# A change to a kernel

A Trainium2 kernel in raw Bass. Each change is traced through the code before it is run; then its result is given, and at the end why.

## The inputs

From the reference program:

~~~python
kernel_name = 'mk_flamingo_gated_d2_seqx_r8_eb0f34'
~~~

The reference program's inputs, by name, type and shape:

~~~text
x: float32 [64, 64, 256]
ctx_1024: float32 [64, 64, 128]
fside_BxSx2_0: float32 [64, 64, 2]
mask_BxS2_bf1: bool [64, 64]
g_xattn: float32 [2]
g_ffn: float32 [2]
L0_xattn_Wq: float32 [256, 256]
L0_xattn_Wkv: float32 [128, 512]
L0_xattn_Wout: float32 [256, 256]
L0_xattn_bout: float32 [256]
L0_ffn_router_weight: float32 [8, 256]
L0_ffn_gate_up_proj: float32 [8, 352, 256]
L0_ffn_down_proj: float32 [8, 256, 176]
L0_ffn_sh_gate_w: float32 [704, 256]
L0_ffn_sh_up_w: float32 [704, 256]
L0_ffn_sh_down_w: float32 [256, 704]
L0_ffn_shared_gate_w: float32 [1, 256]
L1_xattn_Wq: float32 [256, 2048]
L1_xattn_Wk: float32 [128, 1024]
L1_xattn_Wv: float32 [128, 1024]
L1_xattn_Wo: float32 [2048, 256]
L1_ffn_Wg1: float32 [8, 256]
L1_ffn_Wg2: float32 [8, 8]
L1_ffn_Wup: float32 [8, 128, 256]
L1_ffn_bup: float32 [8, 128]
L1_ffn_Wdown: float32 [8, 256, 128]
L1_ffn_bdown: float32 [8, 256]
~~~

## The kernel

This version passes the check below. Parts that the changes do not touch are left out, as marked.

~~~python
import concourse.bass as bass
from concourse import mybir
from contextlib import ExitStack
import numpy as np
F32 = mybir.dt.float32
FR = mybir.dt.float32r
I32 = mybir.dt.int32
U32 = mybir.dt.uint32
U8 = mybir.dt.uint8
ALU = mybir.AluOpType
ACT = mybir.ActivationFunctionType
AX_X = mybir.AxisListType.X
P = 128
ds = bass.ds
B, S, D = 64, 64, 256
CD = 128
T = B * S
NT = T // P
KT = D // P
H0, HD0 = 32, 8
HG = 4
H1, G1 = 16, 8
# ... lines 23 to 33 left out
START = 4
NA = 16
NF = 8
FT = NT // NF
# ... lines 38 to 40 left out
TOP = 2
NJ = TOP * NT + E - 1
# ... lines 43 to 71 left out
    def done(self, ins):
        ins.then_inc(self.sem, 1)
        self.n += 1
        return self.value()
# ... lines 76 to 79 left out
    def wait(self, value=None):
        self.eng.wait_ge(self.sem, self.value() if value is None else value)
def build(nc, a, out):
    with ExitStack() as ctx:
# ... lines 84 to 87 left out
        class Region:
            def __init__(self, at):
                self.at = self.last = at
            def take(self, name, *shape, dtype=F32, over=False):
                n = int(np.prod(shape))
                at = self.last if over else self.at
                t = nc.alloc_sbuf_tensor_at(name, [P, n], dtype, offset=FIRST + 4 * at)
                self.last, self.at = at, max(self.at, at + -(-n // 8) * 8)
                assert self.at <= WORDS, (name, self.at, WORDS)
                v = t[:, :]
                if len(shape) == 1:
                    return v
                names = "abcdef"[:len(shape)]
                return v.rearrange(f"p ({' '.join(names)}) -> p {' '.join(names)}",
                                   **{k: m for k, m in zip(names, shape)})
            def split(self, name, *shape):
                raw = self.take(name + "_raw", *shape)
                lo = self.take(name + "_lo", *shape, dtype=FR, over=True)
                return self.take(name + "_hi", *shape, dtype=FR), lo, raw
            def halves(self, name, *shape):
                return self.take(name + "_hi", *shape, dtype=FR), self.take(name + "_lo", *shape, dtype=FR)
# ... lines 109 to 126 left out
        wts = keep.take("wts", TOP, NT)
# ... lines 128 to 140 left out
        m_hi, m_lo = w1.halves("m", H1, KT, P)
        n_hi, n_lo = w1.halves("n", H1, D)
# ... lines 143 to 146 left out
        mrow = w1.take("mrow", 4 * S, dtype=FR)
        ones_raw = w1.take("ones_raw", P)
        ones = w1.take("ones", P, dtype=FR)
# ... lines 150 to 213 left out
        early = r.at
# ... lines 215 to 228 left out
        f0["own"] = r.take("f0_own", TOP, NT, E)
        assert r.at <= wide + W0N + DOWN0 + SHARED * D
        r = Region(local)
        xg = [r.take(f"xg{n}", D) for n in range(NX)]
        ys = [r.take(f"ys{n}", D) for n in range(NY)]
        r = Region(local + 2 * FT * D)
        xgh, xgl = zip(*(r.halves(f"xg_T{n}", KT, P) for n in range(2)))
        hgh, hgl = zip(*(r.halves(f"hg_T{n}", 2, P) for n in range(2)))
        assert r.at <= local + 2 * FT * D + 2 * KT * FT * P
        r = Region(early)
        q1_raw = r.take("q1_raw", H1, D)
        k1_raw = r.take("k1_raw", G1, CD)
        v1_raw = r.take("v1_raw", G1, CD)
        assert r.at <= f0_end
        r = Region(local + TOP * D)
        o1_raw = r.take("o1_raw", H1, D)
        assert r.at <= early
        r = Region(local)
        xn_b = r.take("xn_b", 2, D)
        yg = xn_b
        xh_b, xl_b = r.halves("xT_b", KT, 2 * P)
        qT = r.take("qT", 4, H1, S)
# ... lines 251 to 257 stand in the diff
        bank = [ctx.enter_context(nc.psum_tensor(f"bank{n}", [P, 512], F32)) for n in range(8)]
        tab = {k: nc.dram_tensor(f"{k}_table", (16, NT * S), F32).ap() for k in ("cos", "sin")}
        biases = nc.dram_tensor("mask_biases", (1, B * S), F32).ap()
        xs_dram = nc.dram_tensor("sorted_x", (ROWS, D), F32).ap()
        ys_dram = nc.dram_tensor("sorted_y", (NJ * P, D), F32).ap()
        names = """x0_loaded x1_loaded x2_loaded x3_loaded const_loaded w0x_loaded w0f_loaded tables_stored tables_loaded
# ... lines 264 to 267 left out
        sel0_loaded sel1_loaded sel1_cast sel_cleared bd_cleared w1_loaded o1_loaded m_psum m_copied n_psum n_copied w0_split w1_split rw_split
        mask_ready biases_stored valid_psum
        b_xn_ready b_xnT_psum b_xh_ready b_xl_ready b_ctx_loaded b_cx_loaded b_q_psum b_q_ready b_cxh b_cxl b_scores b_centred
        b_exp b_recip b_probs b_pT_psum b_pTh b_pTl b_o_psum b_oTh b_oTl b_y_psum b_resid b_mrow
# ... lines 272 to 276 left out
        x_stored0 x_stored1 x_stored2 y_gathered c_added""".split()
# ... lines 278 to 294 left out
        def start(eng, name):
            for n in started[name].split():
                for ph in ("f1",) if n.startswith("f_") else (None,):
                    eng.sem_inc(s[n if ph is None else ph + n[1:]], START)
# ... lines 299 to 302 left out
        def _(sp):
            sp.sem_inc(s["w0f_loaded"], 16)
# ... lines 305 to 323 left out
            for k, dst in (("cos", cosT), ("sin", sinT)):
                for b in range(2):
                    sp.dma_start(dst[64 * b:64 * b + 64, :, :].rearrange("p t c -> p (t c)"),
                                 tab[k][8 * b:8 * b + 8, :].unsqueeze(0).broadcast_to([8, 8, NT * S])).then_inc(
                        s["tables_loaded"], 16)
            sp.wait_ge(s["zeros_ready"], 3)
            with sp.Fori(0, NA) as i:
                sp.wait_ge(s["a_v_psum"], START + i)
                sp.dma_start(ctxT_a.rearrange("p a b -> p (a b)"), a["ctxT"][:, ds(i * 256, 256)]).then_inc(s["a_ctx_loaded"], 16)
                sp.wait_ge(s["w0f_loaded"], i * 16 + 16)
                sp.dma_start(w0_raw[:, ds(i * (W0N // NA), W0N // NA)], a["w0"][:, ds(i * (W0N // NA), W0N // NA)]).then_inc(
                    s["w0f_loaded"], 16)
                sp.dma_start(xs_dram.rearrange("r d -> (r d)")[ds(i * (ROWS * D // NA), ROWS * D // NA)].rearrange(
                    "(p r c) -> p r c", p=P, c=CLEAR), zeros.unsqueeze(1).broadcast_to([P, REPEAT, CLEAR])).then_inc(s["rows_cleared"], 16)
# ... lines 338 to 351 left out
            def load_rows(j):
# ... lines 353 to 355 left out
                sp.dma_start(xg[j % NX], xs_dram[ds(row, P), :]).then_inc(s[f"x{j % NX}_loaded"], 16)
            def store_rows(j):
                sp.wait_ge(s["x_y_ready"], j + 1)
                sp.dma_start(ys_dram[j * P:(j + 1) * P, :], ys[j % NY]).then_inc(s[f"x_stored{j % NY}"], 16)
# ... lines 360 to 369 left out
            for n in range(2):
                sp.wait_ge(s[f"rows_moved{n}"], 16 * TOP * FT * NF // 2)
# ... lines 372 to 383 left out
            sp.dma_start(o1_raw.rearrange("p k n -> p (k n)"), a["wo1"]).then_inc(s["o1_loaded"], 16)
            sp.dma_start(w1_raw, a["w1"]).then_inc(s["o1_loaded"], 16)
            sp.wait_ge(s["n_psum"], H1 // 2)
# ... lines 387 to 389 left out
            with sp.Fori(0, NA) as i:
                sp.wait_ge(s["b_scores"], START + i * 4)
                sp.dma_start(ctxT_b.rearrange("p a b -> p (a b)"), a["ctxT"][:, ds(i * 256, 256)]).then_inc(s["b_ctx_loaded"], 16)
                sp.dma_start(mrow_raw[0:1, :], biases[:, ds(i * 256, 256)]).then_inc(s["b_ctx_loaded"], 16)
                sp.wait_ge(s["b_o_psum"], START + i * 8)
                for half in range(2):
                    sp.dma_start(cx_raw[64 * half:64 * half + 64, :, :],
                                 a["ctx"][ds(i * 4, 4), :, :].rearrange("b k c -> k b c")).then_inc(s["b_cx_loaded"], 16)
# ... lines 398 to 403 left out
            with sp.Fori(0, NF) as i:
                sp.wait_ge(s["f1_resid"], START + i + 1)
                sp.dma_start(os_[:, ds(i * FT, FT), :], x[:, ds(i * FT, FT), :]).then_inc(s["out_stored"], 16)
# ... lines 407 to 410 left out
        def _(pe):
            start(pe, "tensor")
            def split3(dst, lhs, rhs, start, stop):
                (lh, ll), (rh, rl) = lhs, rhs
                pe.matmul(dst, lh, rh, start=start, stop=False, skip_group_check=True)
                pe.matmul(dst, ll, rh, start=False, stop=False, skip_group_check=True)
                return pe.matmul(dst, lh, rl, start=False, stop=stop, skip_group_check=True)
# ... lines 418 to 487 left out
            def late(i, t, lag, step, first):
# ... lines 489 to 519 left out
            def ffn(ph, f, chunks, hidden, gate, up, down, rows_last):
# ... lines 521 to 565 left out
                def spread(i, u, c):
# ... lines 567 to 572 left out
                    pe.matmul(bank[4][0:M, :], f["sel"][:, c, 0:M], f["cT"][u],
                              start=True, stop=True, skip_group_check=True).then_inc(s[f"{ph}_cb_psum"], 1)
# ... lines 575 to 726 left out
            def down_x0(j):
# ... lines 728 to 730 left out
                for h in range(2):
                    m = split3(bank[6 + j % 2][:, 0:D], (hgh[j % 2][0:HALF, h, :], hgl[j % 2][0:HALF, h, :]),
                               tuple(w[h][:, ds(held[j], 1), :].rearrange("p a n -> p (a n)") for w in (dn_hi, dn_lo)), h == 0, h == 1)
# ... lines 734 to 739 left out
            for j in range(NJ + 2):
# ... lines 741 to 744 left out
                expert_at(j + 1)
                if j == 1:
                    pe.wait_ge(s["g_resid"], NF)
                if 1 <= j < NJ + 1:
                    turn_h0(j - 1)
                if j >= 2:
# ... lines 751 to 773 stand in the diff
            pe.wait_ge(s["mask_ready"], 3)
            NB = 4
            def turn_x1(i, first=False):
                pe.wait_ge(s["b_xn_ready"], START + i + 1)
                if not first:
                    pe.wait_ge(s["b_pTh"], START + (i - 1) * NB)
                    pe.wait_ge(s["b_pTl"], START + (i - 1) * NB)
                trb = bank[2][:, :].rearrange("p (k t c) -> p k t c", k=KT, t=2)
                for t in range(2):
                    for k in range(KT):
                        m = pe.transpose(trb[:, k, t, :], xn_b[:, t, k * P:(k + 1) * P], ident)
                m.then_inc(s["b_xnT_psum"], 1)
            def queries1(i, c):
# ... lines 787 to 790 left out
                for u in range(2):
                    for k in range(KT):
                        m = split3(bank[6 + c % 2][:, u * 256:(u + 1) * 256], (m_hi[:, 2 * c + u, k, :], m_lo[:, 2 * c + u, k, :]),
                                   (xh_b[:, k, :], xl_b[:, k, :]), u == 0 and k == 0, k == KT - 1)
                m.then_inc(s["b_q_psum"], 1)
            def scores1(i, b):
                if b == 0:
                    pe.wait_ge(s["b_mrow"], START + i + 1)
# ... lines 799 to 806 stand in the diff
                                  ctxT_b[:, b, :], start=False, stop=(g == G1 - 1), skip_group_check=True)
                m.then_inc(s["b_scores"], 1)
            def turn_probs1(i, b, last):
                pe.wait_ge(s["b_probs"], START + i * NB + b + 1)
                pe.wait_ge(s["b_pTh"], START + i * NB + b)
                pe.wait_ge(s["b_pTl"], START + i * NB + b)
# ... lines 813 to 816 left out
                    m = pe.transpose(bank[2][:, j * P:(j + 1) * P],
                                     probs_b[b].rearrange("p g k -> p (g k)")[:, j * P:(j + 1) * P], ident)
                m.then_inc(s["b_pT_psum"], 1)
            def outputs1(i, b):
                pe.wait_ge(s["b_pTh"], START + i * NB + b + 1)
                pe.wait_ge(s["b_pTl"], START + i * NB + b + 1)
# ... lines 823 to 834 stand in the diff
                    pe.wait_ge(s["b_oTl"], START + i * NB * 2 + 4 * t + 4)
                    pe.wait_ge(s["b_resid"], START + i * 2 + t)
                for h in range(8 * half, 8 * half + 8):
                    j, par, u = h // 4, (h // 2) % 2, h % 2
                    m = split3(bank[3][:, 0:D], (oTh[:, t, j, par, u, :], oTl[:, t, j, par, u, :]),
                               (n_hi[:, h, :], n_lo[:, h, :]), h == 0, h == H1 - 1)
# ... lines 841 to 890 left out
        def _(act):
# ... lines 892 to 905 left out
            def xT_copy(i):
                act.wait_ge(s["a_xnT_psum"], START + i + 1)
                act.wait_ge(s["a_q_psum"], START + i)
                act.activation(xnT_a.rearrange("p k t c -> p (k t c)"), bank[7][:, :], ACT.Copy).then_inc(s["a_xnT_ready"], 1)
            def v_copy(i, t, first=False):
# ... lines 911 to 915 left out
                for par in range(2):
                    rows = slice(64 * par, 64 * par + 64)
                    act.activation(v_bd[rows, t, :, :, par, :].rearrange("p j b d -> p b j d"), vb[rows, t],
                                   ACT.Copy).then_inc(s["a_v_ready"], 1)
            def q_copy(i, t, first=False):
# ... lines 921 to 924 left out
                for b in range(2):
                    rows = slice(64 * b, 64 * b + 64)
                    act.activation(q_bd[rows, :, t, b, :], qs_a[rows, :, t, :], ACT.Copy).then_inc(s["a_q_ready"], 1)
            def pT_copy(i, n):
                act.wait_ge(s["a_pT_psum"], START + i * NS + n + 1)
                act.wait_ge(s["a_o_psum"], START + i * NS + n - 1)
                act.activation(pT_a[n % 2].rearrange("p j c -> p (j c)"), bank[2 + n % 2][:, :], ACT.Copy).then_inc(
                    s["a_pT_ready"], 1)
            def own(i, n):
                act.wait_ge(s["a_o_psum"], START + i * NS + n + 1)
                for b in range(2):
                    c = slice(64 * b, 64 * b + 64)
                    act.activation(oT_a[:, n // 4, n % 4, c], bank[4][:, c], ACT.Copy, scale=ownbatch[:, 64 * b:64 * b + 1]).then_inc(
                        s["a_oT_ready"], 1)
            def attend0(i, first=False, last=False):
                for t in range(NS + 5 if last else NS):
# ... lines 941 to 963 left out
                    if t == 5:
                        act.wait_ge(s["w0f_loaded"], i * 16 + 32)
                        act.activation(w0_hi[:, ds(i * WS, WS)], w0_raw[:, ds(i * WS, WS)], ACT.Copy).then_inc(s["w0_hi"], 1)
# ... lines 967 to 970 left out
            def ffn(ph, f, chunks, hidden, gated):
                last = {c: (hidden - c * P if (c + 1) * P > hidden else P) for c in range(chunks)}
                NL = E + 1 if gated else E
                def xT_high(i, u, k):
                    act.wait_ge(s[f"{ph}_xnT_psum"], START + i * KT + k + 1)
                    act.activation(f["xh"][u][:, k, :], bank[6][:, :], ACT.Copy).then_inc(s[f"{ph}_xh_ready"], 1)
                def logits_copy(i, u):
                    act.wait_ge(s[f"{ph}_logit_psum"], START + i + 1)
                    act.activation(f["lT"][0:NL, :], bank[6][0:NL, :], ACT.Copy if gated else ACT.Tanh).then_inc(
# ... lines 980 to 983 left out
                def weights_high(i, u):
                    act.wait_ge(s[f"{ph}_combT_psum"], START + i + 1)
                    act.activation(f["cT"][u][0:NL, :], bank[6][0:NL, :], ACT.Copy).then_inc(s[f"{ph}_cTh_ready"], 1)
# ... lines 987 to 992 left out
                def high(i, c):
# ... lines 994 to 996 left out
                    act.activation(f["hh"][c % 3][0:M, :], f["act"][c % 3][0:M, :], ACT.Copy).then_inc(
# ... lines 998 to 1024 left out
            def xh_g(i, k):
# ... lines 1026 to 1028 left out
                act.activation(f0["xh"][i % 2][:, k, :], bank[6][:, :], ACT.Copy).then_inc(s["g_xh_ready"], 1)
            def logits_g(i):
                act.wait_ge(s["g_logit_psum"], i + 1)
                act.activation(f0["lT"][0:E + 1, :], bank[6][0:E + 1, :], ACT.Copy).then_inc(s["g_logit_copied"], 1)
# ... lines 1033 to 1041 left out
            def high_g(i, c):
# ... lines 1043 to 1046 left out
                act.activation(f0["hh"][n % 3][0:M, :], f0["s"][n % 3][0:M, :], ACT.Copy).then_inc(s["g_hh_ready"], 1)
            def down_high(h):
                if h == 0:
                    act.wait_ge(s["dn_loaded"], 16 * DOWN_PIECES)
                act.activation(dn_hi[h], dn_raw[h], ACT.Copy).then_inc(s["dn_hi"], 1)
# ... lines 1052 to 1073 left out
            def xh_x0(j):
# ... lines 1075 to 1077 left out
                act.activation(xgh[j % 2].rearrange("p k t -> p (k t)"), bank[j % 2][:, 0:D], ACT.Copy).then_inc(s["x_xh_ready"], 1)
# ... lines 1079 to 1083 left out
            def hh_x0(j):
# ... lines 1085 to 1087 left out
                act.activation(hgh[j % 2][0:HALF].rearrange("p h t -> p (h t)"), bank[4 + j % 2][0:HALF, 0:2 * P], ACT.Copy).then_inc(
                    s["x_hh_ready"], 1)
            def y_x0(j):
# ... lines 1091 to 1093 left out
                act.activation(ys[j % NY], bank[6 + j % 2][:, 0:D], ACT.Copy).then_inc(s["x_y_ready"], 1)
            xh_x0(0)
            for j in range(NJ + 3):
                if j + 1 < NJ:
                    xh_x0(j + 1)
                if j >= 3:
                    y_x0(j - 3)
                if j < NJ:
# ... lines 1102 to 1114 stand in the diff
            def xT_high1(i):
                act.wait_ge(s["b_xnT_psum"], START + i + 1)
                act.wait_ge(s["b_q_psum"], START + i * 8)
                act.activation(xh_b.rearrange("p k t -> p (k t)"), bank[2][:, :], ACT.Copy).then_inc(s["b_xh_ready"], 1)
            def q_copy(i, c):
                act.wait_ge(s["b_q_psum"], START + i * 8 + c + 1)
                act.wait_ge(s["b_scores"], START + i * NB)
                act.activation(qT[:, :, 2 * c:2 * c + 2, :].rearrange("p b h q -> p h b q"),
                               bank[6 + c % 2][:, :].rearrange("p (h b q) -> p h b q", h=2, b=4), ACT.Copy).then_inc(
                    s["b_q_ready"], 1)
            def pth(i, b):
                act.wait_ge(s["b_pT_psum"], START + i * NB + b + 1)
                act.wait_ge(s["b_o_psum"], START + i * NB * 2 + 2 * b)
                act.activation(pTh, bank[2][:, :], ACT.Copy).then_inc(s["b_pTh"], 1)
            def oth(i, b):
                if b % 2 == 0:
                    act.wait_ge(s["b_y_psum"], START + i * 2 + b // 2 - 1)
                for par in range(2):
                    act.wait_ge(s["b_o_psum"], START + i * NB * 2 + 2 * b + par + 1)
                    act.activation(oTh[:, b // 2, :, par, :, (b % 2) * S:(b % 2 + 1) * S],
                                   bank[4 + par][:, :].rearrange("p (j u q) -> p j u q", j=4, u=2), ACT.Copy).then_inc(
                        s["b_oTh"], 1)
            def attend1(i, first=False, last=False):
                def expo(b):
                    act.wait_ge(s["b_centred"], START + i * NB + b + 1)
# ... lines 1140 to 1149 left out
                act.wait_ge(s["b_o_psum"], START + i * 8)
                act.activation(cx_hi, cx_raw, ACT.Copy).then_inc(s["b_cxh"], 1)
# ... lines 1152 to 1175 left out
        def _(pool):
# ... lines 1177 to 1183 left out
            def heads(i, n):
# ... lines 1185 to 1187 left out
                pool.tensor_tensor(k_hd[n % NK], k_rot[:, n % 4, n // 4, :].unsqueeze(1).broadcast_to([P, E, S]),
                                   headmask.unsqueeze(2).broadcast_to([P, E, S]), ALU.mult).then_inc(s["a_khd_ready"], 1)
            def bias(i):
                pool.wait_ge(s["a_xn_ready"], START + i + 1)
                pool.tensor_tensor(x[:, ds(i * 2, 2), :], x[:, ds(i * 2, 2), :],
                                   gbout.unsqueeze(1).broadcast_to([P, 2, D]), ALU.add).then_inc(s["a_bias"], 1)
            def sine(i, swapped, wanted, done):
                pool.wait_ge(s[wanted], START + i + 1)
                pool.sem_inc(s["passed"], 1)
                w = swapped.rearrange("p g t k -> p g (t k)")
                pool.tensor_tensor(w, w, angles(sinT, i), ALU.mult).then_inc(s[done], 1)
            def attend0(i, first=False, last=False):
                for n in range(NS):
# ... lines 1201 to 1213 left out
                    if n == 6:
                        pool.wait_ge(s["w0_hi"], START + i + 1)
                        pool.tensor_tensor(w0_lo[:, ds(i * WS, WS)], w0_raw[:, ds(i * WS, WS)],
                                           w0_hi[:, ds(i * WS, WS)], ALU.subtract).then_inc(s["w0_split"], 1)
# ... lines 1218 to 1225 left out
            pool.sem_inc(s["a_loop_done"], 1)
            pool.wait_ge(s["a_loop_done"], 3)
            pool.wait_ge(s["rows_cleared"], 16 * NA)
            def scatter(i):
                pool.wait_ge(s["g_slots_ready"], i + 1)
                for t in range(FT):
                    for c in range(TOP):
                        at = f0["slots"][:, c, i * FT + t:i * FT + t + 1]
                        pool.indirect_dma_start(out=xs_dram, out_offset=bass.IndirectOffsetOnAxis(ap=at, axis=0),
                                                in_=f0["xn"][i % 2][:, t, :], in_offset=None).then_inc(s[f"rows_moved{i % 2}"], 16)
            for i in range(NF):
                scatter(i)
                if i in (4, 5):
                    h = i - 4
                    pool.wait_ge(s["dn_hi"], h + 1)
                    pool.tensor_tensor(dn_lo[h], dn_raw[h], dn_hi[h], ALU.subtract).then_inc(s["dn_lo"], 1)
            def gather(tile):
                if tile == 0:
                    pool.wait_ge(s["g_table_ready"], 2)
# ... lines 1245 to 1255 stand in the diff
            for tile in range(4):
                gather(tile)
            for i in range(NA):
                for b in range(NB):
                    pool.wait_ge(s["b_recip"], START + i * NB + b + 1)
                    pool.tensor_tensor(probs_b[b], probs_b[b], rs_b[:, b, :].unsqueeze(2).broadcast_to([P, G1, S]),
# ... lines 1262 to 1270 left out
        def _(ve):
# ... lines 1272 to 1298 left out
            def moments(tile, count):
# ... lines 1300 to 1303 left out
                ve.sem_inc(s["passed"], 1)
# ... lines 1305 to 1308 left out
            def stats(n):
                ve.tensor_scalar(sd, mv[:, :, 1], LN_EPS, None, ALU.add).then_inc(s["sd_wanted"], 1)
# ... lines 1311 to 1315 left out
            def normalise(dst, tile):
                return ve.tensor_scalar(dst, x[:, ds(tile, 1), :], rstd[:, ds(tile, 1)], nmr[:, ds(tile, 1)], ALU.mult, ALU.add)
            stats(0)
            NS = 8
            def norm0(i):
# ... lines 1321 to 1324 left out
                ve.sem_inc(s["a_xn_ready"], 1)
            def rope(i, psum, here, swapped, read, wanted):
                ve.wait_ge(s[psum], START + i + 1)
                ve.sem_inc(s["passed"], 1)
# ... lines 1329 to 1334 left out
            def queries_in(i):
                ve.wait_ge(s["a_q_read"], START + i + 1)
                ve.wait_ge(s["a_q_turned"], START + i + 1)
                ve.tensor_tensor(qs_a, qs_a, qw_a, ALU.add).then_inc(s["a_q_sum"], 1)
# ... lines 1339 to 1341 left out
            def keys_in(i):
# ... lines 1343 to 1345 left out
                ve.tensor_tensor(k_rot, ks_a, kw_a, ALU.add).then_inc(s["a_k_ready"], 1)
# ... lines 1347 to 1353 left out
            def centre0(i, n, maximum):
                ve.wait_ge(s["a_pT_psum"], START + i * NS + n - NP + 1)
                st.wait(maximum)
                ve.tensor_tensor(probs_a[n % NP], bank[n % 2][:, :].rearrange("p (h k) -> p h k", h=E),
                                 rm_a[:, n % 2, :].unsqueeze(2).broadcast_to([P, E, S]), ALU.subtract).then_inc(s["a_centred"], 1)
# ... lines 1359 to 1361 left out
            def resid0(i, n):
                if n % 4 == 3:
# ... lines 1364 to 1366 left out
                    xt = x[:, ds(i * 2 + u, 1), :].rearrange("p a d -> p (a d)")
                    ve.scalar_tensor_tensor(out=xt, in0=bank[5][:, 0:D], scalar=gates[:, 0:1], in1=xt,
                                            op0=ALU.mult, op1=ALU.add).then_inc(s["a_resid"], 1)
            def moments0(i, n):
                if n % 4 == 3:
                    ve.wait_ge(s["a_resid"], START + i * 2 + n // 4 + 1)
                    ve.sem_inc(s["passed"], 1)
                    st.done(ve.bn_stats(bn[:, 0, :], x[:, ds(i * 2 + n // 4, 1), :].rearrange("p a d -> p (a d)")))
            def gathered0(i, n):
                if n % 4 == 3:
                    st.wait()
                    ve.sem_inc(s["passed"], 1)
# ... lines 1379 to 1383 left out
            def late(i, t, lag, step, first):
# ... lines 1385 to 1423 left out
            ve.sem_inc(s["a_loop_done"], 1)
# ... lines 1425 to 1439 left out
            def ffn(ph, f, chunks, hidden, gated, gate, out_stats):
# ... lines 1441 to 1518 left out
                def block_(i, u, more):
# ... lines 1520 to 1541 left out
                    for y in range(2):
                        xt = x[:, ds(i * FT + 2 * y, 2), :].rearrange("p a d -> p (a d)")
# ... lines 1544 to 1584 left out
            def norm_g(i):
# ... lines 1586 to 1591 left out
                ve.sem_inc(s["g_xn_ready"], 1)
            def xl_g(i, k):
                ve.wait_ge(s["g_xh_ready"], i * KT + k + 1)
                ve.tensor_tensor(f0["xl"][i % 2][:, k, :], bank[6][:, :], f0["xh"][i % 2][:, k, :], ALU.subtract).then_inc(
                    s["g_xl_ready"], 1)
            def largest_g(i):
# ... lines 1598 to 1610 left out
                ve.sem_inc(s["g_delta_ready"], 1)
            def counts_g(i):
# ... lines 1613 to 1627 left out
                ve.sem_inc(s["g_counted"], 1)
# ... lines 1629 to 1635 left out
            def slots_g(i):
# ... lines 1637 to 1641 left out
                    st.done(ve.tensor_tensor(f0["at"][:, c], f0["own"][:, c, tiles_of(i), :], f0["pos"], ALU.mult))
# ... lines 1643 to 1647 left out
                ve.sem_inc(s["g_slots_ready"], 1)
# ... lines 1649 to 1665 left out
            def table_g():
# ... lines 1667 to 1678 left out
                ve.sem_inc(s["g_table_ready"], 1)
            def places_g():
# ... lines 1681 to 1690 left out
                ve.sem_inc(s["g_table_ready"], 1)
# ... lines 1692 to 1696 left out
            def low_g(i, c):
                n, M = i * NS0 + c, width[c]
                ve.wait_ge(s["g_hh_ready"], n + 1)
                ve.tensor_tensor(f0["hl"][n % 3][0:M, :], f0["s"][n % 3][0:M, :], f0["hh"][n % 3][0:M, :], ALU.subtract).then_inc(
# ... lines 1701 to 1747 left out
            def xl_x0(j):
                ve.wait_ge(s["x_xh_ready"], j + 1)
                ve.tensor_tensor(xgl[j % 2].rearrange("p k t -> p (k t)"), bank[j % 2][:, 0:D],
                                 xgh[j % 2].rearrange("p k t -> p (k t)"), ALU.subtract).then_inc(s["x_xl_ready"], 1)
# ... lines 1752 to 1755 left out
            def hl_x0(j):
                ve.wait_ge(s["x_hh_ready"], j + 1)
                ve.tensor_tensor(hgl[j % 2][0:HALF].rearrange("p h t -> p (h t)"), bank[4 + j % 2][0:HALF, 0:2 * P],
                                 hgh[j % 2][0:HALF].rearrange("p h t -> p (h t)"), ALU.subtract).then_inc(s["x_hl_ready"], 1)
            xl_x0(0)
            for j in range(NJ + 1):
                if j + 1 < NJ:
                    xl_x0(j + 1)
                if j < NJ:
# ... lines 1765 to 1779 stand in the diff
                var, r = mv_new[:, 2:4, 1], rstd[:, ds(i * 2, 2)]
                for t in range(2):
                    st.done(ve.bn_stats(bn[:, 4 + t, :], x[:, ds(i * 2 + t, 1), :].rearrange("p a d -> p (a d)")))
                st.wait()
                ve.sem_inc(s["passed"], 1)
                for t in range(2):
                    st.done(ve.bn_aggr(mv_new[:, 2 + t, :], bn[:, 4 + t, :]))
                st.wait()
                v, guess, part = sd[:, 0:2], sd[:, 2:4], sd[:, 4:6]
                st.done(ve.tensor_scalar(v, var, LN_EPS, None, ALU.add))
                st.wait()
                st.done(ve.tensor_scalar(guess.bitcast(I32), v.bitcast(I32), 1, None, ALU.logical_shift_right))
                st.wait()
                st.done(ve.tensor_scalar(guess.bitcast(I32), guess.bitcast(I32), -1.0, float(0x5F3759DF), ALU.mult, ALU.add))
                st.wait()
                for step in range(3):
                    st.done(ve.tensor_tensor(part, guess, guess, ALU.mult))
                    st.wait()
                    st.done(ve.tensor_tensor(part, part, v, ALU.mult))
                    st.wait()
                    st.done(ve.tensor_scalar(part, part, -0.5, 1.5, ALU.mult, ALU.add))
                    st.wait()
                    st.done(ve.tensor_tensor(r if step == 2 else guess, guess, part, ALU.mult))
                    st.wait()
                st.done(ve.scalar_tensor_tensor(out=nmr[:, ds(i * 2, 2)], in0=mv_new[:, 2:4, 0], scalar=-1.0, in1=r, op0=ALU.mult, op1=ALU.mult))
                st.wait()
            ve.wait_ge(s["w0x_loaded"], 80)
            st.done(ve.tensor_copy(maskrow[0:B, :], maskraw.bitcast(U8)[0:B, :]))
            st.wait()
            st.done(ve.tensor_reduce(validb[0:B, 0:1], maskrow[0:B, :], AX_X, ALU.max))
            st.wait()
            st.done(ve.tensor_copy(valid[0:B, :], validb[0:B, 0:1].broadcast_to([B, P])))
# ... lines 1812 to 1827 stand in the diff
            st.wait()
# ... lines 1829 to 1843 stand in the diff
                                 xh_b.rearrange("p k t -> p (k t)"), ALU.subtract).then_inc(s["b_xl_ready"], 1)
            def resid1(i, t):
                ve.wait_ge(s["b_y_psum"], START + i * 2 + t + 1)
                xt = x[:, ds(i * 2 + t, 1), :].rearrange("p a d -> p (a d)")
                ve.scalar_tensor_tensor(out=xt, in0=bank[3][:, 0:D], scalar=gates[:, 2:3], in1=xt,
                                        op0=ALU.mult, op1=ALU.add).then_inc(s["b_resid"], 1)
            def moments1(i):
                ve.wait_ge(s["b_resid"], START + i * 2 + 2)
                ve.sem_inc(s["passed"], 1)
                moments(i * 2, 2)
            def mask_row(i):
                ve.wait_ge(s["b_ctx_loaded"], i * 32 + 32)
                ve.wait_ge(s["b_scores"], START + i * NB)
                ve.tensor_copy(mrow[0:1, :], mrow_raw[0:1, :]).then_inc(s["b_mrow"], 1)
            def ptl(i, b):
                ve.wait_ge(s["b_pTh"], START + i * NB + b + 1)
                ve.tensor_tensor(pTl, bank[2][:, :], pTh, ALU.subtract).then_inc(s["b_pTl"], 1)
            def otl(i, b):
                for par in range(2):
                    ve.wait_ge(s["b_oTh"], START + i * NB * 2 + 2 * b + par + 1)
                    cols = slice((b % 2) * S, (b % 2 + 1) * S)
                    ve.tensor_tensor(oTl[:, b // 2, :, par, :, cols],
                                     bank[4 + par][:, :].rearrange("p (j u q) -> p j u q", j=4, u=2),
                                     oTh[:, b // 2, :, par, :, cols], ALU.subtract).then_inc(s["b_oTl"], 1)
            def attend1(i, first=False, last=False, more=True):
                def centre(b):
                    ve.wait_ge(s["b_scores"], START + i * NB + b + 1)
                    sc = bank[b % 2][:, :].rearrange("p (g k) -> p g k", g=G1)
                    st.done(ve.tensor_reduce(rm_b[:, b % 2, :], sc, AX_X, ALU.max))
                    ve.wait_ge(s["b_pT_psum"], START + i * NB)
                    st.wait()
                    ve.tensor_tensor(probs_b[b], sc, rm_b[:, b % 2, :].unsqueeze(2).broadcast_to([P, G1, S]),
                                     ALU.subtract).then_inc(s["b_centred"], 1)
                def weigh(b):
                    ve.wait_ge(s["b_exp"], START + i * NB + b + 1)
                    st.done(ve.tensor_reduce(rs_b[:, b, :], probs_b[b], AX_X, ALU.add))
                    st.wait()
                    st.done(ve.reciprocal(rs_b[:, b, :], rs_b[:, b, :]))
                    st.wait()
                    ve.tensor_scalar(rs_b[:, b, :], rs_b[:, b, :], validb[:, ds(i * NB + b, 1)], None,
                                     ALU.mult).then_inc(s["b_recip"], 1)
                centre(0)
                if not first:
# ... lines 1887 to 1894 stand in the diff
                centre(2)
                weigh(1)
                if not last:
                    xT_low1(i + 1)
                centre(3)
                ve.wait_ge(s["b_cxh"], START + i + 1)
                ve.tensor_tensor(cx_lo, cx_raw, cx_hi, ALU.subtract).then_inc(s["b_cxl"], 1)
                ptl(i, 0)
# ... lines 1903 to 1908 stand in the diff
                    moments1(i - 1)
                otl(i, 1)
                ptl(i, 2)
# ... lines 1912 to 1924 stand in the diff
            ve.tensor_tensor(w1_lo, w1_raw, w1_hi, ALU.subtract).then_inc(s["w1_split"], 1)
            attend1(0, first=True)
            with ve.Fori(1, NA - 2) as i:
                st.loop(i, STEPS["b"], 1)
                attend1(i)
            st.end(NA - 2)
            attend1(NA - 2, more=False)
            attend1(NA - 1, more=False, last=True)
# ... lines 1933 to 2016 left out
~~~

## The check

Each version is built for the chip and then run in the instruction-level simulator with its race detector on. The run must end, and the outputs must be finite and agree with the reference within bounds. A version can fail by a data race, a semaphore race, a deadlock, NaN or inf, wrong values, a read of memory that it has not written, or a refusal by the build. The simulator fills memory that was never written with NaN and refuses most reads of bytes that still belong to an earlier tile. The race detector takes semaphore waits and drains, with what follows from them, as order. Queue order serves between TensorE's matmuls and transposes, except in the row-tile case below; on another engine it does not order a compute instruction's write after an earlier compute instruction's read, whatever the distance. It also counts as data races, when nothing orders them, two engines on one PSUM bank and 32-partition quadrant, reads included; two matmuls from different row tiles of one tiling mode into one bank and quadrant; and two Pool instructions in which different Q7 cores both read or both write the same 16 partitions, the cores being counted from each operand's start partition. A wait on an engine's compute instruction covers its earlier compute instructions. Most reads of SBUF or PSUM bytes last written under another tensor's name are refused, padding included.

## Change 1, to the kernel above

~~~diff
--- before.py
+++ after.py
@@ -251,7 +251,10 @@
         cx_hi, cx_lo, cx_raw = r.split("cx", 4, CD)
         probs_b = [r.take(f"probs_b{n}", G1, S) for n in range(4)]
         pTh, pTl = r.halves("pT_b", 4 * P)
+        late = Region(r.at)
         oTh, oTl = r.halves("oT_b", 2, 4, 2, 2, P)
+        yg1 = late.take("yg1", TOP, D)
+        assert late.at <= early
         rm_b = w1.take("rm_b", 2, G1)
         rs_b = w1.take("rs_b", 4, G1)
         assert w1.at <= w0.at
@@ -751,23 +754,24 @@
                     down_x0(j - 2)
             pe.wait_ge(s["w1_loaded"], 16 * (H1 + 8))
             pe.wait_ge(s["x_y_ready"], NJ)
-            for h in range(H1):
-                if h >= 2:
-                    pe.wait_ge(s["m_copied"], h - 1)
-                for k in range(KT):
-                    m = pe.matmul(bank[h % 2][:, k * P:(k + 1) * P], q1_raw[:, h, k * P:(k + 1) * P], k1_raw[:, h // 2, :],
-                                  start=True, stop=True)
+            for c in range(H1 // 2):
+                if c >= 4:
+                    pe.wait_ge(s["m_copied"], c - 3)
+                for u in range(2):
+                    for k in range(KT):
+                        m = pe.matmul(bank[c % 4][:, (2 * u + k) * P:(2 * u + k + 1) * P], q1_raw[:, 2 * c + u, k * P:(k + 1) * P],
+                                      k1_raw[:, c, :], start=True, stop=True)
                 m.then_inc(s["m_psum"], 1)
             pe.wait_ge(s["o1_loaded"], 32)
             for c in range(H1 // 2):
-                if c >= 2:
-                    pe.wait_ge(s["n_copied"], c - 1)
+                if c >= 4:
+                    pe.wait_ge(s["n_copied"], c - 3)
                 for u in range(2):
-                    m = pe.matmul(bank[2 + c % 2][:, u * D:(u + 1) * D], v1_raw[:, c, :], o1_raw[:, 2 * c + u, :],
+                    m = pe.matmul(bank[4 + c % 4][:, u * D:(u + 1) * D], v1_raw[:, c, :], o1_raw[:, 2 * c + u, :],
                                   start=True, stop=True)
                 m.then_inc(s["n_psum"], 1)
             pe.wait_ge(s["mask_ready"], 1)
-            pe.wait_ge(s["m_copied"], H1)
+            pe.wait_ge(s["m_copied"], H1 // 2)
             pe.matmul(bank[0][:, 0:B], valid[0:B, :], ident[0:B, 0:B], start=True, stop=True).then_inc(s["valid_psum"], 1)
             pe.wait_ge(s["mask_ready"], 2)
             pe.wait_ge(s["n_copied"], H1 // 2)
@@ -799,8 +803,8 @@
                     pe.wait_ge(s["b_q_ready"], START + i * 8 + 8)
                     pe.wait_ge(s["b_ctx_loaded"], i * 32 + 32)
                 pe.wait_ge(s["b_centred"], START + i * NB + b - 1)
-                pe.matmul(bank[b % 2][:, :].rearrange("p (g k) -> p g k", g=G1), ones[0:1, :],
-                          mrow[0:1, b * S:(b + 1) * S].unsqueeze(1).broadcast_to([1, G1, S]),
+                pe.matmul(bank[b % 2][:, :].rearrange("p (g k) -> p g k", g=G1), ones,
+                          mrow[:, b * S:(b + 1) * S].unsqueeze(1).broadcast_to([P, G1, S]),
                           start=True, stop=False, skip_group_check=True)
                 for g in range(G1):
                     m = pe.matmul(bank[b % 2][:, g * S:(g + 1) * S], qT[:, b, 2 * g:2 * g + 2, :].rearrange("p h q -> p (h q)"),
@@ -823,12 +827,14 @@
                 if b == 0:
                     pe.wait_ge(s["b_cxh"], START + i + 1)
                     pe.wait_ge(s["b_cxl"], START + i + 1)
-                for par in range(2):
-                    pe.wait_ge(s["b_oTh"], START + i * NB * 2 + 2 * b - 1 + par)
-                    pe.wait_ge(s["b_oTl"], START + i * NB * 2 + 2 * b - 1 + par)
-                    rows = slice(64 * par, 64 * par + 64)
-                    split3(bank[4 + par][:, :], (cx_hi[rows, b, :], cx_lo[rows, b, :]), (pTh[rows, :], pTl[rows, :]),
-                           True, True).then_inc(s["b_o_psum"], 1)
+                pe.wait_ge(s["b_oTh"], START + i * NB * 2 + 2 * b)
+                pe.wait_ge(s["b_oTl"], START + i * NB * 2 + 2 * b)
+                for n, (c, p) in enumerate(((cx_hi, pTh), (cx_lo, pTh), (cx_hi, pTl))):
+                    for par in range(2):
+                        rows = slice(64 * par, 64 * par + 64)
+                        m = pe.matmul(bank[4 + par][:, :], c[rows, b, :], p[rows, :], start=(n == 0), stop=(n == 2), skip_group_check=True)
+                        if n == 2:
+                            m.then_inc(s["b_o_psum"], 1)
             def project1(i, t, half):
                 if half == 0:
                     pe.wait_ge(s["b_oTh"], START + i * NB * 2 + 4 * t + 4)
@@ -1102,13 +1108,13 @@
                     silu_x0(j)
                 if 1 <= j < NJ + 1:
                     hh_x0(j - 1)
-            for h in range(H1):
-                act.wait_ge(s["m_psum"], h + 1)
-                act.activation(m_hi[:, h].rearrange("p k c -> p (k c)"), bank[h % 2][:, 0:256], ACT.Copy).then_inc(
+            for c in range(H1 // 2):
+                act.wait_ge(s["m_psum"], c + 1)
+                act.activation(m_hi[:, 2 * c:2 * c + 2].rearrange("p u k c -> p (u k c)"), bank[c % 4][:, :], ACT.Copy).then_inc(
                     s["scalar_steps"], 1)
             for c in range(H1 // 2):
                 act.wait_ge(s["n_psum"], c + 1)
-                act.activation(n_hi[:, 2 * c:2 * c + 2, :].rearrange("p u n -> p (u n)"), bank[2 + c % 2][:, :],
+                act.activation(n_hi[:, 2 * c:2 * c + 2, :].rearrange("p u n -> p (u n)"), bank[4 + c % 4][:, :],
                                ACT.Copy).then_inc(s["scalar_steps"], 1)
             NB = 4
             SCALE1 = float(CD) ** -0.5
@@ -1245,11 +1251,13 @@
                     for n in range(NY):
                         pool.wait_ge(s[f"x_stored{n}"], 16 * len(range(n, NJ, NY)))
                 else:
-                    pool.wait_ge(s["c_added"], tile)
+                    if tile != 1:
+                        pool.wait_ge(s["c_added"], tile)
                     if tile % 2 == 0:
                         pool.wait_ge(s["b_xnT_psum"], START + tile // 2)
+                rows = yg1 if tile == 1 else yg
                 for c in range(TOP):
-                    pool.indirect_dma_start(out=yg[:, c, :], out_offset=None, in_=ys_dram,
+                    pool.indirect_dma_start(out=rows[:, c, :], out_offset=None, in_=ys_dram,
                                             in_offset=bass.IndirectOffsetOnAxis(ap=place_of[:, c, tile:tile + 1], axis=0)).then_inc(
                         s["y_gathered"], 16)
             NB = 4
@@ -1765,15 +1773,21 @@
                     product_x0(j)
                 if j >= 1:
                     hl_x0(j - 1)
-            def add_tile(tile):
-                ve.wait_ge(s["y_gathered"], tile * 32 + 32)
+            def add_tile(tile, rows=yg, more=0):
+                ve.wait_ge(s["y_gathered"], (tile + more) * 32 + 32)
                 xt = x[:, ds(tile, 1), :].rearrange("p a d -> p (a d)")
                 for c in range(TOP):
-                    m = ve.scalar_tensor_tensor(out=xt, in0=yg[:, c, :], scalar=wts[:, c, ds(tile, 1)], in1=xt, op0=ALU.mult, op1=ALU.add)
+                    m = ve.scalar_tensor_tensor(out=xt, in0=rows[:, c, :], scalar=wts[:, c, ds(tile, 1)], in1=xt, op0=ALU.mult, op1=ALU.add)
                     if c == 0:
                         st.done(m)
                         st.wait()
                 m.then_inc(s["c_added"], 1)
+            def norm1(i):
+                ve.wait_ge(s["b_xnT_psum"], START + i)
+                st.done(normalise(xn_b[:, 0:1, :], i * 2))
+                st.done(normalise(xn_b[:, 1:2, :], i * 2 + 1))
+                st.wait()
+                ve.sem_inc(s["b_xn_ready"], 1)
             def stats_b(i):
                 ve.wait_ge(s["c_added"], i * 2 + 2)
                 ve.sem_inc(s["passed"], 1)
@@ -1812,16 +1826,17 @@
             st.done(ve.tensor_scalar(maskrow[0:B, :], maskrow[0:B, :], 1.0, -MASKED, ALU.subtract, ALU.mult))
             st.wait()
             ve.sem_inc(s["mask_ready"], 1)
-            for h in range(H1):
-                ve.wait_ge(s["scalar_steps"], h + 1)
-                ve.tensor_tensor(m_lo[:, h].rearrange("p k c -> p (k c)"), bank[h % 2][:, 0:256],
-                                 m_hi[:, h].rearrange("p k c -> p (k c)"), ALU.subtract).then_inc(s["m_copied"], 1)
-            add_tile(0)
-            add_tile(1)
+            for c in range(H1 // 2):
+                ve.wait_ge(s["scalar_steps"], c + 1)
+                ve.tensor_tensor(m_lo[:, 2 * c:2 * c + 2].rearrange("p u k c -> p (u k c)"), bank[c % 4][:, :],
+                                 m_hi[:, 2 * c:2 * c + 2].rearrange("p u k c -> p (u k c)"), ALU.subtract).then_inc(s["m_copied"], 1)
+            add_tile(0, more=1)
+            add_tile(1, yg1)
             stats_b(0)
+            norm1(0)
             for c in range(H1 // 2):
-                ve.wait_ge(s["scalar_steps"], H1 + c + 1)
-                ve.tensor_tensor(n_lo[:, 2 * c:2 * c + 2, :].rearrange("p u n -> p (u n)"), bank[2 + c % 2][:, :],
+                ve.wait_ge(s["scalar_steps"], H1 // 2 + c + 1)
+                ve.tensor_tensor(n_lo[:, 2 * c:2 * c + 2, :].rearrange("p u n -> p (u n)"), bank[4 + c % 4][:, :],
                                  n_hi[:, 2 * c:2 * c + 2, :].rearrange("p u n -> p (u n)"), ALU.subtract).then_inc(s["n_copied"], 1)
             ve.wait_ge(s["valid_psum"], 1)
             st.done(ve.tensor_copy(validb, bank[0][:, 0:B]))
@@ -1829,15 +1844,10 @@
             ve.sem_inc(s["mask_ready"], 1)
             ve.wait_ge(s["n_psum"], H1 // 2)
             st.done(ve.memset(ones_raw, 1.0))
+            st.done(ve.memset(mrow.bitcast(F32), 0.0))
             st.wait()
             ve.tensor_copy(ones, ones_raw).then_inc(s["mask_ready"], 1)
             NB = 4
-            def norm1(i):
-                ve.wait_ge(s["b_xnT_psum"], START + i)
-                st.done(normalise(xn_b[:, 0:1, :], i * 2))
-                st.done(normalise(xn_b[:, 1:2, :], i * 2 + 1))
-                st.wait()
-                ve.sem_inc(s["b_xn_ready"], 1)
             def xT_low1(i):
                 ve.wait_ge(s["b_xh_ready"], START + i + 1)
                 ve.tensor_tensor(xl_b.rearrange("p k t -> p (k t)"), bank[2][:, :],
@@ -1887,8 +1897,6 @@
                     otl(i - 1, 3)
                     resid1(i - 1, 0)
                 if not last:
-                    add_tile(i * 2 + 3)
-                    stats_b(i + 1)
                     norm1(i + 1)
                 centre(1)
                 weigh(0)
@@ -1903,6 +1911,8 @@
                 weigh(2)
                 weigh(3)
                 otl(i, 0)
+                if more:
+                    add_tile(i * 2 + 4)
                 ptl(i, 1)
                 if not first:
                     resid1(i - 1, 1)
@@ -1912,13 +1922,15 @@
                 if not last:
                     mask_row(i + 1)
                 otl(i, 2)
+                ptl(i, 3)
                 if more:
-                    add_tile(i * 2 + 4)
-                ptl(i, 3)
-            norm1(0)
+                    add_tile(i * 2 + 5)
+                    stats_b(i + 2)
             xT_low1(0)
             mask_row(0)
             add_tile(2)
+            add_tile(3)
+            stats_b(1)
             ve.wait_ge(s["o1_loaded"], 32)
             st.done(ve.tensor_copy(w1_hi, w1_raw))
             st.wait()
~~~

### Trace

1. Hunks in order.
 - Region: `yg1` (TOP·D = 512 words) is laid over the start of `oTh`.
 - PE prologue: m takes 8 turns in banks 0-3 and n 8 turns in banks 4-7; `m_copied` now ends at 8.
 - `scores1`: the mask matmul uses all 128 rows of `ones` and `mrow`.
 - `outputs1`: the two row halves are interleaved in banks 4 and 5, with one pair of waits.
 - ACT: copies match the new m and n turns; `scalar_steps` counts 8+8.
 - Pool: `gather(1)` goes to `yg1` without a `c_added` wait.
 - DVE: `add_tile` gains `rows` and `more`, `norm1(0)` moves before the n copies, `mrow` is zeroed, and `add_tile`/`stats_b` run one pair earlier.

2. Where does `yg1` lie? From `local`: `xn_b` 512, `xT_b` 1024, `qT` 4096, `cx` 1024 (raw and lo share), `probs_b` 2048, `pT_b` 1024. So `yg1` is words 9728-10240. `o1_raw` is 512-4608 and `q1_raw` starts at `early`. The new assert keeps `yg1` below `early`. The value of `early` is left out, so the assert cannot be evaluated.

3. Can `gather(1)` overwrite a live buffer? It follows `gather(0)` on Pool, whose waits cover every `x_stored`. The last store follows `x_y_ready`, which follows the down matmuls and their hh/hl inputs. Expert-phase users are finished. The occupants of 9728-10240 in the gate phase are left out, but that phase feeds the scatter and experts.

4. Can ACT write `oTh` while DVE still reads `yg1`? `stats_b(0)` waits `c_added` 2, then `norm1(0)` gives `b_xn_ready`, PE `turn_x1(0)` follows, and `oth(0,0)` waits `b_o_psum`. That chain orders the read first. `oTh` is rewritten under its own name for b=0 and b=1 before `project1` reads t=0.

5. Semaphore `y_gathered`: tiles 0 and 1 may be in flight together, 4 DMAs, 64 in all. `add_tile(0, more=1)` waits 64 and `add_tile(1, yg1)` waits 64, so a partial mixture cannot pass. Tile 2 needs `c_added` 2 and `b_xnT_psum` START+1; its wait is 96, the full total then. Tile 3 needs `c_added` 3; its wait is 128.

6. `yg` is `xn_b`. `norm1(0)` writes it after `c_added` 2, hence after tile 0 is read. `gather(2)` waits for `turn_x1(0)` to finish its transposes. `norm1(1)` follows `add_tile(3)` and `stats_b(1)`. In a middle trip i=5, `norm1(6)` reads tiles 12 and 13, added and given statistics in trip 4. `gather(14)` waits `b_xnT_psum` START+7, which is after `turn_x1(6)`. Tile 15 waits `c_added` 15.

7. Does `add_tile(2i+4)` after `otl(i, 0)` deadlock? Its gather needs `c_added` 2i+4, already given, and `turn_x1(i+1)`, already finished because `xT_low1(i+1)` stands above. The Pool lines that place the later gathers are left out. Pool's printed waits are on `b_recip`, all four of which DVE has given by `weigh(3)`. For tile 2i+5, the old `add_tile` stood before `weigh(0)` of trip i+1, so its gather had to precede that trip's first `b_recip` wait. DVE can therefore get it at the end of trip i as well.

8. Totals: before the loop tiles 0-3. Trips 0..13 with `more` add 4..31 and call `stats_b` for 2..15. `attend1(14)` only runs `norm1(15)`. Per-loop `st` steps: two `add_tile`, one `stats_b`, one `norm1`, as before, so `STEPS["b"]` keeps its value. `stats_b(i+2)` waits `c_added` 2i+6, exactly what `add_tile(2i+5)` gives.

9. m turns: c=0 writes bank 0 columns 0-511 in four start/stop matmuls, ordered (u,k), matching "p u k c"; `k1_raw[:, c]` equals the old h//2. c=4 waits `m_copied` 1, c=7 waits 4. DVE copies only after ACT (`scalar_steps` c+1), so both have left the bank and they never read one bank together. Each matmul is its own group, so clearing the `has_written` bits of the bank harms nothing; the Trainium skill's PSUM page says the data stays.

10. n turns: banks 4-7 are free, since PE waited `x_y_ready` NJ. c=4 waits `n_copied` 1. DVE waits 8+c+1 on `scalar_steps`. The valid matmul in bank 0 waits `m_copied` 8. Queries and outputs in banks 4-7 come after `n_copied` 8. Left-out lines with old m or `scalar_steps` totals cannot be excluded.

11. Mask matmul: `ones` is 1 everywhere, `mrow` rows 1-127 are 0 and row 0 is the mask, so the sum over rows is unchanged. Are those rows written first? `memset(mrow.bitcast(F32), 0.0)` runs under the same tensor before `mask_ready` 3. `mask_row(0)` follows its `st.wait()`, and PE waits `b_mrow`. The memset stands behind the same `n_psum` wait as the adjacent `ones_raw`. Is an F32-typed zero legal for a float32r operand? The Trainium skill does not say; zero has the same bits, but a builder check on the producer's dtype remains a small risk.

12. `outputs1`: the old par=1 wait was 8i+2b, which both halves now use. ACT and DVE give those for b-1 without needing bank 4 of b. For b=0, i=0 it is START. Rows 0-63 write only bank 4, rows 64-127 only bank 5, so different row tiles never share a bank. The three products are the same. The par 0 increment is issued before par 1, and the skill's TensorE page has matmuls completing in program order, so ACT's +1 and +2 keep their meaning.

13. DVE scratch: `stats_b` uses `bn` 4-5, `mv_new` 2-3 and `sd`, with an `st.wait()` after each step. Its `rstd`/`nmr` columns for pair i+2 differ from those `norm1(i+1)` reads. `add_tile` touches x tiles apart from `resid1(i-1)`.

14. Weighing: no fault follows from the printed lines. The riskiest access is the early write of `yg1`, closed by the `x_stored` waits before it, and by `c_added` 2 → `b_xn_ready` → `b_o_psum` before `oTh`. Remaining doubts are the region assert, the float32r memset and unseen waits on changed totals. The forecast is a pass.

Verdict before the run: it passes the check (chance of passing: 81 in 100).

### Result

The version passed the check. It also gave the right result on a Trainium2 chip.

## Why change 1 passed

A near version failed with a semaphore race:

~~~text
SemaphoreRace: DVE (I-15511) waits for semaphore $233 y_gathered >= 32, which can be met by Pool (I-13256) (incremented it to 16), Pool (I-13259) (incremented it to 32) and also by Pool (I-13262) (incremented it to 48), Pool (I-13265) (incremented it to 64): on hardware the wait may pass after either.
~~~

From that version to this one:

~~~diff
--- before.py
+++ after.py
@@ -1774,6 +1774,6 @@
                 if j >= 1:
                     hl_x0(j - 1)
-            def add_tile(tile, rows=yg):
-                ve.wait_ge(s["y_gathered"], tile * 32 + 32)
+            def add_tile(tile, rows=yg, more=0):
+                ve.wait_ge(s["y_gathered"], (tile + more) * 32 + 32)
                 xt = x[:, ds(tile, 1), :].rearrange("p a d -> p (a d)")
                 for c in range(TOP):
@@ -1831,5 +1831,5 @@
                 ve.tensor_tensor(m_lo[:, 2 * c:2 * c + 2].rearrange("p u k c -> p (u k c)"), bank[c % 4][:, :],
                                  m_hi[:, 2 * c:2 * c + 2].rearrange("p u k c -> p (u k c)"), ALU.subtract).then_inc(s["m_copied"], 1)
-            add_tile(0)
+            add_tile(0, more=1)
             add_tile(1, yg1)
             stats_b(0)
~~~

The easiest place to break is `y_gathered`. The change lets `gather(1)` skip `pool.wait_ge(s["c_added"], tile)` and write `yg1`, so four indirect DMAs, 16 each, can be in flight on one semaphore. A wait for 32 could then be met by increments of tile 1's DMAs while a row of tile 0 is still landing.

The near version had that wait: `add_tile(0)` with `tile * 32 + 32` gives 32. Its message lists Pool increments to 16 and 32, and also to 48 and 64, as able to meet `y_gathered >= 32`; these are likely the two DMAs of tile 0 and the two of tile 1.

This version calls `add_tile(0, more=1)`, so `(tile + more) * 32 + 32` is 64. `add_tile(1, yg1)` also waits 64, the full sum of all four. Later gathers stay behind `c_added`: tile 2 starts after 2 and is waited at 96, tile 3 after 3 and at 128, so only one tile is then outstanding.

The deciding rule comes from the message and from the Trainium skill's DMA page: when DMAs in flight share a semaphore and some are ordered neither after the wait nor after the increments it counts, an intermediate count is meaningless, and only the full total with theirs shows that the data landed. In the passing kernel before the change, the `c_added` wait in `gather(1)` protected the wait for 32.

The trace in hindsight. The forecast was right. Step 5 decided it: up to four DMAs in flight, both waits at 64, then 96 and 128. The closing step ranked the `yg1` overlay as riskiest, yet step 5 had already closed the semaphore. The recount agrees: `yg1` at words 9728 to 10240, tiles 4 to 31 added in trips 0 to 13, `stats_b` for 2 to 15. Steps 2, 3, 7 and 10 rested partly on left-out lines: the value of `early`, former occupants, the later gathers, old totals. The pass settles these for this build, and the float32r memset of step 11 too; the chip run gave the right result.

To carry over. When a change removes the wait that kept two indirect DMA groups apart on one semaphore, recount every wait on it: each must ask for the full total of all DMAs that can then be in flight, save those ordered after the wait or after the increments it counts, even for the first group's data.
